# Rescheduling the attention-phase side work: 24 slots per batch, split-off square reductions, and moved engines and scratch for the norm and hi/lo steps

A Trainium2 kernel in raw Bass, reviewed for correctness before it was run.

## The reference

~~~python
import numpy as np
import jax
import jax.numpy as jnp
def _softmax(x, axis=-1):
    return jax.nn.softmax(x, axis=axis)
def _gelu(x):
    return jax.nn.gelu(x, approximate=True)
def _silu(x):
    return jax.nn.silu(x)
def _sigmoid(x):
    return jax.nn.sigmoid(x)
def _layernorm(x, axis=-1, eps=1e-05):
    m = jnp.mean(x, axis=axis, keepdims=True)
    v = jnp.var(x, axis=axis, keepdims=True)
    return (x - m) / jnp.sqrt(v + eps)
def _scatter_add(tgt, idx, src, axis=0):
    return tgt.at[idx].add(src)
def _segment_sum(src, seg, n):
    return jax.ops.segment_sum(src, seg, n)
kernel_name = 'mk_cond_resid_d2_seqx_r4_64bf8c'
def setup_inputs(seed: int=0):
    np.random.seed(seed)
    _w = jnp.asarray
    def _rec_inputs():
        import jax
        import jax.numpy as jnp
        _rk = jax.random.key(seed)
        x = -0.0003929 + 0.9999 * jax.random.normal(jax.random.fold_in(_rk, 1), (16, 256, 512), jnp.float32)
        _lenS = 256 - jax.random.randint(jax.random.fold_in(_rk, 7), (16,), 0, max(1, 256 // 4) + 1, jnp.int32)
        _lenS2 = 256 - jax.random.randint(jax.random.fold_in(_rk, 8), (16,), 0, max(1, 256 // 4) + 1, jnp.int32)
        cond_2048 = 0.00782532 + 1.00527 * jax.random.normal(jax.random.fold_in(_rk, 11), (16, 512), jnp.float32)
        return (x, cond_2048)
    x, cond_2048 = _rec_inputs()
    def _L0_cond_setup():
        import jax, jax.numpy as jnp
        import numpy as np
        HEADS = 16
        EPS = 1e-06
        def _rms_norm(x, g):
            xf = x.astype(jnp.float32)
            y = xf * jax.lax.rsqrt(jnp.mean(xf * xf, axis=-1, keepdims=True) + EPS)
            return y.astype(x.dtype) * g
        key = jax.random.key(seed)
        ks = jax.random.split(key, 6)
        b, n, dim, emb_dim = (4, 512, 512, 512)
        d_head = dim // HEADS
        return {'x': jax.random.normal(ks[0], (b, n, dim), jnp.float32), 'emb': jax.random.normal(ks[1], (b, 1, emb_dim), jnp.float32), 'W_emb': jax.random.normal(ks[2], (emb_dim, 2 * dim), jnp.float32) * emb_dim ** (-0.5), 'b_emb': jnp.zeros((2 * dim,), jnp.float32), 'g_norm': jnp.ones((dim,), jnp.float32), 'W_qkv': jax.random.normal(ks[3], (dim, 3 * dim), jnp.float32) * dim ** (-0.5), 'g_q': jnp.ones((d_head,), jnp.float32), 'g_k': jnp.ones((d_head,), jnp.float32), 'W_out': jax.random.normal(ks[4], (dim, dim), jnp.float32) * dim ** (-0.5)}
    _L0_cond_all = _L0_cond_setup()
    _L0_cond_in = {k: v for k, v in _L0_cond_all.items() if k in ('W_emb', 'b_emb', 'g_norm', 'W_qkv', 'g_q', 'g_k', 'W_out')}
    del _L0_cond_all
    def _L1_cond_setup():
        import jax, jax.numpy as jnp
        import numpy as np
        B, T, D = (16, 128, 512)
        key = jax.random.key(seed)
        k0, k1, k2, k3 = jax.random.split(key, 4)
        scale = 1.0 / np.sqrt(D)
        return {'initial_state': jax.random.normal(k0, (B, D), jnp.float32), 'inputs': jax.random.normal(k1, (B, T, D), jnp.float32), 'W_ih': jax.random.normal(k2, (D, 3 * D), jnp.float32) * scale, 'W_hh': jax.random.normal(k3, (D, 3 * D), jnp.float32) * scale, 'b_ih': jnp.zeros((3 * D,), jnp.float32), 'b_hh': jnp.zeros((3 * D,), jnp.float32)}
    _L1_cond_all = _L1_cond_setup()
    _L1_cond_in = {k: v for k, v in _L1_cond_all.items() if k in ('W_ih', 'W_hh', 'b_ih', 'b_hh')}
    del _L1_cond_all
    return {'x': x, 'cond_2048': cond_2048, 'L0_cond_W_emb': _L0_cond_in['W_emb'], 'L0_cond_b_emb': _L0_cond_in['b_emb'], 'L0_cond_g_norm': _L0_cond_in['g_norm'], 'L0_cond_W_qkv': _L0_cond_in['W_qkv'], 'L0_cond_g_q': _L0_cond_in['g_q'], 'L0_cond_g_k': _L0_cond_in['g_k'], 'L0_cond_W_out': _L0_cond_in['W_out'], 'L1_cond_W_ih': _L1_cond_in['W_ih'], 'L1_cond_W_hh': _L1_cond_in['W_hh'], 'L1_cond_b_ih': _L1_cond_in['b_ih'], 'L1_cond_b_hh': _L1_cond_in['b_hh']}
def reference(x, cond_2048, L0_cond_W_emb, L0_cond_b_emb, L0_cond_g_norm, L0_cond_W_qkv, L0_cond_g_q, L0_cond_g_k, L0_cond_W_out, L1_cond_W_ih, L1_cond_W_hh, L1_cond_b_ih, L1_cond_b_hh):
    import jax
    import jax.numpy as jnp
    def _L0_cond_ref(x, emb, W_emb, b_emb, g_norm, W_qkv, g_q, g_k, W_out):
        import jax, jax.numpy as jnp
        import numpy as np
        HEADS = 16
        EPS = 1e-06
        def _rms_norm(x, g):
            xf = x.astype(jnp.float32)
            y = xf * jax.lax.rsqrt(jnp.mean(xf * xf, axis=-1, keepdims=True) + EPS)
            return y.astype(x.dtype) * g
        b, n, dim = x.shape
        h = HEADS
        d = dim // h
        scale_shift = emb @ W_emb + b_emb
        scale, shift = jnp.split(scale_shift, 2, axis=-1)
        xn = _rms_norm(x, g_norm) * (1.0 + scale) + shift
        qkv = xn @ W_qkv
        qkv = qkv.reshape(b, n, 3, h, d)
        q, k, v = jnp.moveaxis(qkv, 2, 0)
        q = jnp.swapaxes(q, 1, 2)
        k = jnp.swapaxes(k, 1, 2)
        v = jnp.swapaxes(v, 1, 2)
        q = _rms_norm(q, g_q)
        k = _rms_norm(k, g_k)
        logits = jnp.einsum('bhqd,bhkd->bhqk', q, k) * d ** (-0.5)
        attn = jax.nn.softmax(logits, axis=-1)
        o = jnp.einsum('bhqk,bhkd->bhqd', attn, v)
        o = jnp.swapaxes(o, 1, 2).reshape(b, n, dim)
        return o + o @ W_out
    def _L1_cond_ref(initial_state, inputs, W_ih, W_hh, b_ih, b_hh):
        import jax, jax.numpy as jnp
        import numpy as np
        B, T, D = (16, 128, 512)
        def cell(h, x):
            gi = x @ W_ih + b_ih
            gh = h @ W_hh + b_hh
            i_r, i_z, i_n = jnp.split(gi, 3, axis=-1)
            h_r, h_z, h_n = jnp.split(gh, 3, axis=-1)
            r = jax.nn.sigmoid(i_r + h_r)
            z = jax.nn.sigmoid(i_z + h_z)
            n = jnp.tanh(i_n + r * h_n)
            h_new = (1.0 - z) * n + z * h
            return (h_new, h_new)
        xs = jnp.swapaxes(inputs, 0, 1)
        _, hs = jax.lax.scan(cell, initial_state, xs)
        return jnp.swapaxes(hs, 0, 1)
    x = x + _L0_cond_ref(x, cond_2048[:, None, :], L0_cond_W_emb, L0_cond_b_emb, L0_cond_g_norm, L0_cond_W_qkv, L0_cond_g_q, L0_cond_g_k, L0_cond_W_out)
    x = x + _L1_cond_ref(cond_2048, x, L1_cond_W_ih, L1_cond_W_hh, L1_cond_b_ih, L1_cond_b_hh)
    return x
_drawn_inputs = setup_inputs
def setup_inputs(seed=0):
    import zlib
    import numpy as np
    out = dict(_drawn_inputs(seed))
    spreads = {'L0_cond_b_emb': (0.0, 0.1),
     'L0_cond_g_norm': (1.0, 0.2),
     'L0_cond_g_q': (1.0, 0.6),
     'L0_cond_g_k': (1.0, 0.6),
     'L1_cond_b_ih': (0.0, 0.311),
     'L1_cond_b_hh': (0.0, 0.499)}
    factors = {}
    for name, (base, spread) in spreads.items():
        noise = np.random.default_rng([zlib.crc32(name.encode()), seed]).standard_normal(out[name].shape)
        drawn = base * np.exp(spread * noise) if base else spread * noise
        out[name] = jnp.asarray(drawn.astype(out[name].dtype))
    for name, factor in factors.items():
        out[name] = (out[name] * factor).astype(out[name].dtype)
    return out
~~~

## The kernel before

This version passed the check below.

Parts that the change does not touch are left out, as marked.

~~~python
from contextlib import ExitStack
import concourse.bass as bass
from concourse import mybir
F32 = mybir.dt.float32
F32R = mybir.dt.float32r
BF16 = mybir.dt.bfloat16
ALU = mybir.AluOpType
ACT = mybir.ActivationFunctionType
AXX = mybir.AxisListType.X
NB = 16
T = 256
D = 512
NH = 16
DH = 32
KC = 4
ST = 8
NT = T // ST
EPS = 1e-6
ADDR = 16512
class Sem:
    def __init__(self, handle):
        self.h = handle
# ... lines 23 to 26 left out
class Queues:
    def __init__(self):
        self.q = {}
    def put(self, engine, fn, waits, sem, k):
        tok = sem.up(k) if sem is not None else None
        self.q.setdefault(engine, []).append((list(waits), fn, sem, k))
        return tok
    def emit(self, engine, eng):
# ... lines 35 to 46 left out
def cond_resid_kernel(nc, x, cond, W_emb, b_emb, g_norm, W_qkv, g_q, g_k, W_out, W_ih, W_hh, b_ih, b_hh, out):
    gscr = nc.dram_tensor("gscr", [NT, 128, 4, 5, 128], F32, kind="Internal").ap()
    xscr = nc.dram_tensor("xscr", [T, NB, D], F32, kind="Internal").ap()
    with ExitStack() as ctx:
        def sem(name):
            return Sem(ctx.enter_context(nc.semaphore(name)))
        Q = Queues()
        def pe(fn, *waits, inc=None):
            return Q.put("pe", fn, waits, inc, 1)
        def dve(fn, *waits, inc=None):
            return Q.put("dve", fn, waits, inc, 1)
        def act(fn, *waits, inc=None):
            return Q.put("act", fn, waits, inc, 1)
        before = [None]
        def pool(fn, *waits, inc):
            before[0] = Q.put("pool", fn, [before[0], *waits], inc, 1)
            return before[0]
        def dma(dst, src, *waits, inc):
            return Q.put("sp", lambda e: e.dma_start(dst, src), waits, inc, 16)
        arena = ctx.enter_context(nc.sbuf_tensor("arena", [128, 207 * 1024 // 4], F32))
# ... lines 67 to 117 left out
        V = sb("V", [128, 2, 2, D])
# ... lines 119 to 121 left out
        P = sb("P", [128, 2, 4, T])
        PT = sb("PT", [128, 4, 2, 128])
# ... lines 124 to 162 left out
        GI = [GI0, GI1]
# ... lines 164 to 171 left out
        ps = ctx.enter_context(nc.psum_tensor("ps", [128, 8, 512], F32))
# ... lines 173 to 176 left out
        pM = ps[:, 7, :]
        (s_lc, s_lwe, s_lw, s_lwo, s_x, s_xr, s_id, s_cT, s_cTs, s_ss, s_aff, s_ws, s_wi, s_ssx, s_rx, s_xs, s_xT, s_xn,
         s_xh, s_xlo, s_qkv, s_raw, s_sq, s_red, s_rq, s_nrm, s_qT, s_qTs, s_kTs, s_kst, s_qst, s_v, s_S, s_mx, s_ex, s_ri,
         s_rb, s_P, s_pa, s_pd, s_rT, s_pv, s_o, s_op, s_x1) = (
            sem(n) for n in ("s_lc s_lwe s_lw s_lwo s_x s_xr s_id s_cT s_cTs s_ss s_aff s_ws s_wi s_ssx s_rx s_xs s_xT s_xn "
                             "s_xh s_xlo s_qkv s_raw s_sq s_red s_rq s_nrm s_qT s_qTs s_kTs s_kst s_qst s_v s_S s_mx s_ex s_ri "
                             "s_rb s_P s_pa s_pd s_rT s_pv s_o s_op s_x1").split())
        s_xo = [sem("s_xo0"), sem("s_xo1")]
        xtok = {}
        def x_load(b):
            xtok["x"] = dma(xb, x[b].rearrange("(i p) d -> p i d", p=128), xtok.get("xT"), inc=s_x)
        x_load(0)
        dma(cnat, cond, inc=s_lc)
        dma(vnat[0:8, :], b_emb.rearrange("(c p) -> c p", p=128), inc=s_lc)
        dma(vnat[8:12, :], g_norm.rearrange("(c p) -> c p", p=128), inc=s_lc)
        for j in range(4):
            dma(vnat[12:13, 32 * j:32 * j + 32], g_q.rearrange("(o p) -> o p", o=1), inc=s_lc)
            t_cs = dma(vnat[13:14, 32 * j:32 * j + 32], g_k.rearrange("(o p) -> o p", o=1), inc=s_lc)
        t_we = dma(wemb, W_emb.rearrange("(c p) n -> p c n", p=128), inc=s_lwe)
        t_wl = [dma(wstage[:, :, g * D:(g + 1) * D], W_qkv[:, g * D:(g + 1) * D].rearrange("(c p) n -> p c n", p=128), inc=s)
                for g, s in ((1, s_lw), (0, sem("s_lw0")), (2, sem("s_lw2")))]
        t_wo = dma(wout, W_out.rearrange("(c p) n -> p c n", p=128), inc=s_lwo)
        t_id0 = pool(lambda e: e.memset(ident, 0.0), inc=s_id)
        t_id = pool(lambda e: e.affine_select(out=ident, in_=ident, compare_op=ALU.not_equal, fill=1.0,
                                              base=0, pattern=[[-1, 128]], channel_multiplier=1), t_id0, inc=s_id)
        t_idr = pool(lambda e: e.tensor_copy(identr, ident), t_id, inc=s_id)
        t_mh = pool(lambda e: e.memset(mh, -0.5), inc=s_id)
        def x_square(b):
            for i in range(2):
                r = sqn[0] % 2
                sqn[0] += 1
                xtok["ssx"] = act(lambda e, i=i, r=r: e.activation(sq[:, r, :], xb[:, i, :], ACT.Square,
                                                                   accum_out=ssx[:, i:i + 1]),
                                  xtok["x"], sqfree.get(r), xtok.get("rx"), inc=s_ssx)
                sqfree[r] = xtok["ssx"]
            t = pool(lambda e: e.tensor_scalar(msx, ssx, 1.0 / D, EPS, ALU.mult, ALU.add),
                     xtok["ssx"], xtok.get("rx"), inc=s_rx)
            xtok["rx"] = pool(lambda e: e.tensor_tensor(rx, msx, mh[:, 0:2], ALU.pow),
                              t, t_mh, xtok.get("xs"), inc=s_rx)
        def x_scale(b):
            for i in range(2):
                xtok["xs"] = dve(lambda e, i=i: e.tensor_scalar(xb[:, i, :], xb[:, i, :], rx[:, i:i + 1], None, ALU.mult),
                                 xtok["rx"], inc=s_xs)
        misc = {"free": []}
        def x_transpose(b, half):
            v = pM.rearrange("p (c t) -> p c t", c=2)
            waits = [xtok["xs"], t_id, *misc["free"]]
            for k in range(2):
                for i in range(2):
                    c = 2 * half + k
                    last = k == 1 and i == 1
                    tok = pe(lambda e, k=k, i=i, c=c: e.transpose(v[:, k, 128 * i:128 * i + 128],
                                                                  xb[:, i, 128 * c:128 * c + 128], ident),
                             *waits, inc=s_xT if last else None)
            if half:
                xtok["xT"] = tok
            for k in range(2):
                c = 2 * half + k
                xtok["xf"] = dve(lambda e, k=k, c=c: e.tensor_scalar(xf[:, c, :], v[:, k, :], Aff[:, c, b:b + 1],
                                                                     Shf[:, c, b:b + 1], ALU.mult, ALU.add),
                                 tok, t_aff, xtok.get(("xl", c)), inc=s_xn)
            misc["free"] = [xtok["xf"]]
            h = slice(2 * half, 2 * half + 2)
            t = act(lambda e: e.copy(xh[:, h, :], xf[:, h, :]), xtok["xf"], xtok.get("qkv"), inc=s_xh)
            xtok["xn"] = dve(lambda e: e.tensor_tensor(xl[:, h, :], xf[:, h, :], xh[:, h, :].bitcast(F32), ALU.subtract),
                             t, xtok.get("qkv"), inc=s_xlo)
            xtok[("xl", 2 * half)] = xtok[("xl", 2 * half + 1)] = xtok["xn"]
        sqn = [0]
        sqfree = {}
        rawn = [0]
        rawfree = {}
        redfree = {}
        gtok = {}
        ready = {}
        stok = {}
        used = {}
        def project(b, i, g):
            waits = [xtok["xn"], t_ws[g], *misc["free"]]
            m = slice(128 * i, 128 * i + 128)
            n = slice(g * D, (g + 1) * D)
            for c in range(KC):
                for k, (xp, wp) in enumerate(((xh, wqh), (xl, wqh), (xh, wql))):
                    tok = pe(lambda e, c=c, k=k, xp=xp, wp=wp: e.matmul(pM, xp[:, c, m], wp[:, c, n],
                                                                        start=(c == 0 and k == 0),
                                                                        stop=(c == KC - 1 and k == 2)),
                             *waits, inc=s_qkv if (c, k) == (KC - 1, 2) else None)
            xtok["qkv"] = tok
            if g == 2:
                t = act(lambda e: e.copy(V[:, b % 2, i, :], pM), tok, used.get(("pv", b - 2)), inc=s_v)
                ready.setdefault(b, []).append(t)
                misc["free"] = [t]
                return
            r = rawn[0] % 2
            rawn[0] += 1
            t1 = act(lambda e: e.copy(raw[:, r, :], pM), tok, rawfree.get(r), inc=s_raw)
            z = sqn[0] % 2
            sqn[0] += 1
            t2 = act(lambda e: e.activation(sq[:, z, :], pM, ACT.Square), tok, sqfree.get(z), inc=s_sq)
            misc["free"] = [t1, t2]
            t3 = dve(lambda e: e.tensor_reduce(ssq[:, r, :], sq[:, z, :].rearrange("p (h d) -> p h d", d=DH), AXX,
                                               ALU.add), t2, redfree.get(r), inc=s_red)
            sqfree[z] = t3
            t4 = pool(lambda e: e.tensor_scalar(msq[:, r, :], ssq[:, r, :], 1.0 / DH, EPS, ALU.mult, ALU.add),
                      t3, redfree.get(r), inc=s_rq)
            t5 = pool(lambda e: e.tensor_tensor(rq[:, r, :], msq[:, r, :], mh, ALU.pow), t4, t_mh,
                      redfree.get(("n", r)), inc=s_rq)
            redfree[r] = t5
            gtok[(b, i, g)] = (r, t1, t5)
        def normalize(b, i, g):
            r, t1, t5 = gtok[(b, i, g)]
            rv = raw[:, r, :].rearrange("p (h d) -> p h d", d=DH)
            t6 = dve(lambda e: e.tensor_tensor(rv, rv, rq[:, r, :].unsqueeze(2).to_broadcast([128, NH, DH]), ALU.mult),
                     t1, t5, inc=s_nrm)
            redfree[("n", r)] = t6
            gtok[(b, i, g)] = (r, t6)
        def turn(b, i, g):
            r, t6 = gtok.pop((b, i, g))
            v = pM.rearrange("p (c t) -> p c t", c=KC)
            waits = [t6, t_id, *misc["free"]]
            for c in range(KC):
                tok = pe(lambda e, c=c: e.transpose(v[:, c, :], raw[:, r, 128 * c:128 * c + 128], ident),
                         *waits, inc=s_qT if c == KC - 1 else None)
            rawfree[r] = tok
            if g == 0:
                t = dve(lambda e: e.tensor_scalar(qh[:, i, :, :], v, gqs, None, ALU.mult), tok, t_gq, stok.get("q"), inc=s_qTs)
                t = dve(lambda e: e.scalar_tensor_tensor(out=ql[:, i, :, :], in0=v, scalar=gqs, in1=qh[:, i, :, :].bitcast(F32),
                                                         op0=ALU.mult, op1=ALU.subtract), t, stok.get("q"), inc=s_qTs)
            else:
                t = act(lambda e: e.copy(kh[:, i, :, :], v), tok, stok.get("k"), inc=s_kTs)
                t = dve(lambda e: e.tensor_tensor(kl[:, i, :, :], v, kh[:, i, :, :].bitcast(F32), ALU.subtract), t,
                        stok.get("k"), inc=s_kTs)
            misc["free"] = [t]
            gtok[("t", g)] = t
        def stack(b, g):
            for r in range(4):
                src = ((qh, ql)[r // 2], (kh, kl)[r % 2])[g]
                for j in range(4):
                    t = dma(st[b % 2][1 - g][32 * r:32 * r + 32, j].bitcast(F32), src[32 * j:32 * j + 32].bitcast(F32), gtok[("t", g)],
                            used.get(("S", b - 2)), *t_pre, inc=(s_qst, s_kst)[g])
            stok["qk"[g]] = t
            ready.setdefault(b, []).append(t)
        NU = NB * 8
        at = {}
        def unit(U):
            return U // 8, U % 4, (U % 8) // 4
        def a_scores(U):
# ... lines 323 to 325 left out
            for j in range(4):
                tok = pe(lambda e, j=j: e.matmul(pS[e2][:, j, :], qst[:, j, i, c, :], kst[:, j, :, c, :],
                                                 start=True, stop=True),
                         *ready[b], at.get(("ex", U - 2)), inc=s_S if j == 3 else None)
            at[("S", U)] = tok
            if U % 8 == 7:
                used[("S", b)] = tok
            at[("mx", U)] = dve(lambda e: e.tensor_reduce(nmx[:, e2, :], pS[e2], AXX, ALU.max, negate=True),
                                tok, at.get(("ex", U - 2)), inc=s_mx)
        def a_exp(U):
            e2 = U % 2
            for j in range(4):
                tok = act(lambda e, j=j: e.activation(P[:, e2, j, :], pS[e2][:, j, :], ACT.Exp, bias=nmx[:, e2, j:j + 1],
                                                      accum_out=rsum[:, e2, j:j + 1]),
                          at[("mx", U)], at.get(("T", U - 2), bt["bn"]), at.get(("ri", U - 2)), inc=s_ex if j == 3 else None)
            at[("ex", U)] = tok
        def a_turn(U):
# ... lines 343 to 347 left out
            for j in range(4):
                for k in range(2):
                    tok = pe(lambda e, j=j, k=k: e.transpose(pP[:, j, k, :], P[:, e2, j, 128 * k:128 * k + 128], ident),
                             at[("ex", U)], at.get(("pa", U - 1)), at.get(("pd", U - 1)),
                             inc=s_P if (j, k) == (3, 1) else None)
            at[("T", U)] = tok
            at[("rT", U)] = pe(lambda e: e.transpose(pR[e2], rB[:, e2, :], ident), at[("rb", U)],
                               at.get(("rc", U - 1)), at.get(("o", U - 1)), inc=s_rT)
            at[("pa", U)] = act(lambda e: e.copy(PT[:, 0:2, :, :], pP[:, 0:2, :, :]), at[("T", U)], at.get(("pv", U - 1)),
                                inc=s_pa)
            at[("pd", U)] = dve(lambda e: e.tensor_copy(PT[:, 2:4, :, :], pP[:, 2:4, :, :]), at[("T", U)],
                                at.get(("pv", U - 1)), inc=s_pd)
            at[("rc", U)] = act(lambda e: e.copy(rTs[:, e2, :], pR[e2]), at[("rT", U)], at.get(("o", U - 2)), inc=s_pa)
        def a_out(U):
            b, c, i = unit(U)
            e2 = U % 2
            for k in range(2):
                for j in range(4):
                    h = 4 * c + j
                    tok = pe(lambda e, j=j, k=k, h=h: e.matmul(pO[e2][32 * j:32 * j + 32, :],
                                                               V[:, b % 2, k, 32 * h:32 * h + 32], PT[:, j, k, :],
                                                               start=(k == 0), stop=(k == 1)),
                             at[("rc", U)], at[("pd", U)], at.get(("o", U - 1)),
                             inc=s_pv if (j, k) == (3, 1) else None)
            at[("pv", U)] = tok
            if U % 8 == 7:
                used[("pv", b)] = tok
            at[("o", U)] = dve(lambda e: e.tensor_tensor(oT[:, b % 2, c, 128 * i:128 * i + 128], pO[e2], rTs[:, e2, :],
                                                         ALU.mult),
                               tok, at[("rc", U)], used.get(("op", b - 2, i)), inc=s_o)
        def r_load(b):
            xtok["r"] = dma(xres, x[b].rearrange("(i p) d -> p i d", p=128), used.get(("x1", b - 1)), inc=s_xr)
        def out_proj(b, i):
            waits = [at[("o", 8 * b + 4 * i + 3)], t_wi, *misc["free"]]
            for c in range(KC):
                tok = pe(lambda e, c=c: e.matmul(pM, oT[:, b % 2, c, 128 * i:128 * i + 128], wout[:, c, :],
                                                 start=(c == 0), stop=(c == KC - 1)),
                         *waits, inc=s_op if c == KC - 1 else None)
            used[("op", b, i)] = tok
            t = dve(lambda e: e.tensor_tensor(x1s[:, i, :], pM, xres[:, i, :], ALU.add), tok, xtok["r"],
                    used.get(("xo", i)), inc=s_x1)
            misc["free"] = [t]
            if i:
                used[("x1", b)] = t
            used[("xo", i)] = dma(xscr[128 * i:128 * i + 128, b, :], x1s[:, i, :], t, inc=s_xo[i])
        x_square(0)
        x_scale(0)
        for c in range(KC):
            t_cT = pe(lambda e, c=c: e.transpose(pM[:, NB * c:NB * c + NB], cnat[:, 128 * c:128 * c + 128],
                                                 ident[0:NB, 0:NB]), t_cs, t_id)
        t_vT = pe(lambda e: e.transpose(pM[:, 128:142], vnat, ident[0:14, 0:14]), t_cs, inc=s_cT)
        t_vTs = dve(lambda e: e.tensor_copy(vT, pM[:, 128:142]), t_vT, inc=s_cTs)
        t_cTs = dve(lambda e: e.tensor_copy(condT, pM[:, 0:KC * NB].rearrange("p (c b) -> p c b", c=KC)),
                    t_vT, inc=s_cTs)
        pss = ps[:, 6, 0:2 * KC * NB].rearrange("p (m b) -> p m b", b=NB)
        for m in range(2 * KC):
            for c in range(KC):
                t_ss = pe(lambda e, m=m, c=c: e.matmul(pss[:, m, :], wemb[:, c, 128 * m:128 * m + 128], condT[:, c, :],
                                                       start=(c == 0), stop=(c == KC - 1)),
                          t_cTs, t_we, inc=s_ss if (m, c) == (2 * KC - 1, KC - 1) else None)
        t_a = dve(lambda e: e.tensor_tensor(Aff, pss[:, 0:KC, :], vT[:, 0:KC].unsqueeze(2).to_broadcast([128, KC, NB]),
                                            ALU.add), t_ss, t_vTs, inc=s_aff)
        dve(lambda e: e.tensor_tensor(Shf, pss[:, KC:2 * KC, :], vT[:, KC:2 * KC].unsqueeze(2).to_broadcast([128, KC, NB]),
                                      ALU.add), inc=s_aff)
        t_gq0 = dve(lambda e: e.tensor_scalar(gqs, vT[:, 12:13], float(DH) ** -0.5, None, ALU.mult), inc=s_aff)
        t_gq = dve(lambda e: e.tensor_tensor(gqs, gqs, vT[:, 13:14], ALU.mult), t_gq0, inc=s_aff)
        t_aff = dve(lambda e: e.scalar_tensor_tensor(out=Aff, in0=Aff, scalar=1.0,
                                                     in1=vT[:, 8:12].unsqueeze(2).to_broadcast([128, KC, NB]),
                                                     op0=ALU.add, op1=ALU.mult), t_a, inc=s_aff)
        misc["free"] = [t_cTs]
        t_ws = {}
        for k, g in enumerate((1, 0, 2)):
            n = slice(g * D, (g + 1) * D)
            t = act(lambda e, n=n: e.copy(wqh[:, :, n], wstage[:, :, n]), t_wl[k], inc=s_ws)
            t_ws[g] = dve(lambda e, n=n: e.tensor_tensor(wql[:, :, n], wstage[:, :, n], wqh[:, :, n].bitcast(F32), ALU.subtract),
                          t, inc=s_ws)
            if k == 0:
                x_transpose(0, 0)
                x_transpose(0, 1)
                x_load(1)
        t_pre = [t_ws[2], t_ss]
        for c in range(KC):
            t_wi = dve(lambda e, c=c: e.tensor_tensor(wout[:, c, 128 * c:128 * c + 128], wout[:, c, 128 * c:128 * c + 128],
                                                      ident, ALU.add), t_wo, t_id, inc=s_wi)
        x_square(1)
        project(0, 0, 1)
        project(0, 1, 1)
        normalize(0, 0, 1)
        turn(0, 0, 1)
        project(0, 0, 0)
        normalize(0, 1, 1)
        turn(0, 1, 1)
        stack(0, 1)
        project(0, 1, 0)
        normalize(0, 0, 0)
        turn(0, 0, 0)
        project(0, 0, 2)
        normalize(0, 1, 0)
        turn(0, 1, 0)
        stack(0, 0)
        project(0, 1, 2)
        x_scale(1)
        x_transpose(1, 0)
        x_transpose(1, 1)
        def slots(b):
            n, m = b + 1, b + 2
            s = {k: [] for k in range(16)}
            def place(k, f, *a):
                s[k].append(lambda: f(*a))
            if m < NB:
                place(0, x_load, m)
            if n < NB:
                order = [(0, 1), (1, 1), (0, 0), (1, 0)]
                for k, (i, g) in enumerate(order):
                    place(2 * k + 2, normalize, n, i, g)
                    place(2 * k + 3, turn, n, i, g)
                    place(2 * k, project, n, i, g)
                place(5, stack, n, 1)
                place(9, stack, n, 0)
                place(8, project, n, 0, 2)
                place(10, project, n, 1, 2)
            if b:
                place(1, out_proj, b - 1, 1)
            place(3, r_load, b)
            place(11 if n < NB else 9, out_proj, b, 0)
            if m < NB:
                place(6, x_square, m)
                place(10, x_scale, m)
                place(12, x_transpose, m, 0)
                place(14, x_transpose, m, 1)
            if m == NB:
                place(13, b_load)
            if n == NB:
                place(0, b_weights)
                place(4, b_first)
                for g in range(3):
                    place(3 + 2 * g, b_split, g)
                place(11, first_turn)
                for g in range(3):
                    place(12 + g, first_gate, g)
            return s
        (s_bl, s_bb, s_bz, s_b0, s_bn, s_bias, s_lwh, s_1T, s_1c, s_g, s_gb, s_gh, s_gx, s_rn, s_z, s_tr, s_u, s_w, s_n, s_d,
         s_tz, s_h, s_hc, s_og) = (
            sem(n) for n in ("s_bl s_bb s_bz s_b0 s_bn s_bias s_lwh s_1T s_1c s_g s_gb s_gh s_gx s_rn s_z s_tr s_u s_w s_n s_d "
                             "s_tz s_h s_hc s_og").split())
        s_xl, s_st, s_gl, s_out = ([sem(f"{n}{e}") for e in range(2)] for n in ("s_xl", "s_st", "s_gl", "s_out"))
        s_lwi = [sem(f"s_lwi{g}") for g in range(3)]
        s_wsp = sem("s_wsp")
        bt = {}
        t_P = []
        F = [ps[:, 3, :], ps[:, 4, :], ps[:, 5, :]]
        ffree = {}
        gn = [0]
        x_v = xscr.rearrange("(t s) b d -> t (s b) d", s=ST)
        def t_xo(tt):
            i = tt // (NT // 2)
            return (s_xo[i], s_xo[i].n)
        def load_x1(tt):
            bt[("xl", tt)] = dma(x1n[tt % 2], x_v[tt], t_xo(tt), *bt["E"], bt.get(("1T", tt - 2)), inc=s_xl[tt % 2])
        def f_turn(tt, bank=F[2], free=()):
            v = bank.rearrange("p (c t) -> p c t", c=KC)
            for c in range(KC):
                tok = pe(lambda e, c=c: e.transpose(v[:, c, :], x1n[tt % 2][:, 128 * c:128 * c + 128], ident),
                         bt[("xl", tt)], bt.get(("1c", tt - 1)), *(free or t_P), inc=s_1T if c == KC - 1 else None)
            bt[("1T", tt)] = tok
            t = act(lambda e: e.copy(x1h[:, tt % 2, :, :], v), tok, bt["wi"], bt.get(("gi", tt - 2)), inc=s_1c)
            bt[("1c", tt)] = dve(lambda e: e.tensor_tensor(x1l[:, tt % 2, :, :], v, x1h[:, tt % 2, :, :].bitcast(F32),
                                                           ALU.subtract), t, bt.get(("gi", tt - 2)), inc=s_1c)
            if 2 <= tt + 2 < NT:
                load_x1(tt + 2)
        def f_gate(tt, g, h, c):
# ... lines 519 to 523 left out
            n = slice(256 * h, 256 * h + 256)
            for m, (xp, wp) in enumerate(((x1h, wih_h), (x1l, wih_h), (x1h, wih_l))):
                tok = pe(lambda e, m=m, xp=xp, wp=wp: e.matmul(F[k][:, n], xp[:, tt % 2, c, :],
                                                               wp[:, c, g * D + 256 * h:g * D + 256 * h + 256],
                                                               start=(c == 0 and m == 0), stop=(c == KC - 1 and m == 2)),
                         bt[("1c", tt)], bt["wl"], *ffree.get(k, t_P), inc=s_g if last and m == 2 else None)
            if last:
                ffree[k] = [store_gate(tt, g, F[k], tok)]
        def store_gate(tt, g, bank, tok):
            e2 = tt % 2
            k = 4 if g == 2 else 2 + g
            t = t1 = dve(lambda e: e.tensor_tensor(nat[e2][:, k, :], bank, bias[:, g * D:(g + 1) * D], ALU.add),
                         tok, bt["bias"], bt.get(("st", tt - 2)), used[("op", NB - 1, 1)] if e2 else None, inc=s_gb)
            put = [4]
# ... lines 538 to 549 left out
            return t1
        def first_turn():
            load_x1(0)
            load_x1(1)
            f_turn(0, pM, misc["free"])
            misc["free"] = [bt[("1c", 0)]]
        def first_gate(g):
            waits = [bt[("1c", 0)], bt["wl"], *misc["free"]]
            for c in range(KC):
                for m, (xp, wp) in enumerate(((x1h, wih_h), (x1l, wih_h), (x1h, wih_l))):
                    tok = pe(lambda e, c=c, m=m, xp=xp, wp=wp: e.matmul(pM, xp[:, 0, c, :], wp[:, c, g * D:(g + 1) * D],
                                                                        start=(c == 0 and m == 0),
                                                                        stop=(c == KC - 1 and m == 2)),
                             *waits, inc=s_g if (c, m) == (KC - 1, 2) else None)
            misc["free"] = [store_gate(0, g, pM, tok)]
        def load_g(tt):
            v = gscr[tt].rearrange("(s b) j g f -> j b s (g f)", s=ST)
            w = xscr.rearrange("(t s) b (j f) -> t j b s f", s=ST, j=4)
            g = GI[tt % 2].bitcast(F32)
            waits = [bt[("gz", tt % 2)], *bt.get(("used", tt - 2), [])]
            for j in range(4):
                dma(g[32 * j:32 * j + 16, :, 5, :], w[tt, j], t_xo(tt), *waits, inc=s_gl[tt % 2])
            for j in range(4):
                bt[("gl", tt)] = dma(g[32 * j:32 * j + 16, :, 0:5, :].rearrange("p s g f -> p s (g f)"), v[j],
                                     bt[("st", tt)], *waits, inc=s_gl[tt % 2])
        def b_load():
            t_E = bt["E"] = [stok["k"], stok["q"], xtok["qkv"], *rawfree.values(), *sqfree.values()]
            t_hz = pool(lambda e: e.memset(hG, 0.0), *t_E, inc=s_bz)
            bt[("gz", 0)] = pool(lambda e: e.memset(GI[0].bitcast(F32), 0.0), inc=s_bz)
            for j in range(4):
                bt["h0"] = dma(hG[32 * j:32 * j + 16, 1, :], cond[:, 128 * j:128 * j + 128], t_hz, inc=s_b0)
            for j in range(4):
                bt["wh"] = dma(whh[32 * j:32 * j + 32, :, :],
                               W_hh[128 * j:128 * j + 128, :].rearrange("(c f) n -> f c n", c=KC), *t_E, inc=s_lwh)
        def b_weights():
            for g in range(3):
                n = slice(g * D, (g + 1) * D)
                bt[("wi", g)] = dma(wst[:, :, n], W_ih[:, n].rearrange("(c p) n -> p c n", p=128), used[("S", NB - 2)],
                                    inc=s_lwi[g])
            bt["wi"] = bt[("wi", 2)]
        def b_split(g):
            n = slice(g * D, (g + 1) * D)
            t = act(lambda e: e.copy(wih_h[:, :, n], wst[:, :, n]), bt[("wi", g)], inc=s_wsp)
            bt["wl"] = dve(lambda e: e.tensor_tensor(wih_l[:, :, n], wst[:, :, n], wih_h[:, :, n].bitcast(F32), ALU.subtract),
                           t, inc=s_wsp)
        def b_bias_load():
            dma(bias, b_ih.rearrange("(o n) -> o n", o=1).to_broadcast([128, 3 * D]), inc=s_bl)
            bt["bl"] = dma(bhh, b_hh.rearrange("(o n) -> o n", o=1).to_broadcast([128, 3 * D]), inc=s_bl)
            t_bz = pool(lambda e: e.memset(rest[0], 0.0), inc=s_bz)
            for k in range(3):
                bt["bb"] = dma(rest[0][32 * k:32 * k + 4, :], b_hh[2 * D:3 * D].rearrange("(j f) -> j f", j=4), t_bz, inc=s_bb)
        def b_bias():
# ... lines 602 to 604 left out
            for k in range(3):
                t = dve(lambda e, k=k: e.tensor_copy(parts[k], rest[k]), t, inc=s_bn)
                if k < 2:
                    t = dve(lambda e, k=k: e.tensor_tensor(rest[k + 1], rest[k], parts[k], ALU.subtract), t, inc=s_bn)
            t = dve(lambda e: e.memset(bsum, 0.0), t, inc=s_bn)
            t2 = dve(lambda e: e.memset(selb, 0.0), t, inc=s_bn)
            for k in range(3):
                q = slice(32 * k, 32 * k + 32)
                dve(lambda e, q=q, k=k: e.tensor_copy(bsum[q, :], parts[k][q, :]), t2, inc=s_bn)
                bt["bn"] = dve(lambda e, q=q, k=k: e.tensor_copy(selb[q, :].rearrange("p (j m) -> p j m", j=4),
                                                                 ident[q, 32 * k:32 * k + 4].unsqueeze(2)
                                                                 .to_broadcast([32, 4, 32])), t2, inc=s_bn)
        def b_first():
            bt[("hc", -1, 0)] = bt[("hc", -1, 1)] = dve(lambda e: e.transpose(hT, hG[:, 1, :]), bt["h0"], inc=s_hc)
            bt[("h", -1)] = bt["h0"]
        b_bias_load()
        b_bias()
        a_scores(0)
        a_exp(0)
        for U in range(NU):
            b = U // 8
            s = slots(b)
            u = U % 8
            if U + 1 < NU:
                a_scores(U + 1)
            if U:
                a_out(U - 1)
            if U + 1 < NU:
                a_exp(U + 1)
            for f in s[2 * u]:
                f()
            a_turn(U)
            for f in s[2 * u + 1]:
                f()
        a_out(NU - 1)
        t_P[:] = [at[("ex", NU - 1)], at[("pa", NU - 1)], at[("pd", NU - 1)], at[("o", NU - 1)],
                  used[("S", NB - 1)]]
        def inject(t):
            for k in range(2):
                pe(lambda e, k=k: e.matmul(ps[:, 0, 0:128], identr, GI[(t // ST) % 2][:, t % ST, 2 * k, :], start=(k == 0),
                                           stop=False, skip_group_check=True),
                   bt[("gl", t // ST)], bt.get(("v", t - 1)), *(t_P if t == 0 else [t_idr]))
            pe(lambda e: e.matmul(ps[:, 0, 128:256], selb, bsum, start=False, stop=False, skip_group_check=True), bt["bn"])
            for k in range(2):
                pe(lambda e, k=k: e.matmul(ps[:, 1, 0:128], identr, GI[(t // ST) % 2][:, t % ST, 2 * k + 1, :], start=(k == 0),
                                           stop=False, skip_group_check=True), bt.get(("tz", t - 1)))
        whg = whh.rearrange("p c (g n) -> p c g n", g=3)
        p_n = ps[:, 0, 128:256]
        def step(t, fill):
# ... lines 654 to 657 left out
            for c in range(KC):
                for j in range(4):
                    t_rn = pe(lambda e, c=c, j=j: e.matmul(ps[32 * j:32 * j + 32, 0, 0:256], hT[:, 32 * c:32 * c + 32],
                                                           whg[:, c, 0:3:2, 128 * j:128 * j + 128],
                                                           start=False, stop=(c == KC - 1), skip_group_check=True),
                              bt[("hc", t - 1, c // 2)], bt["wh"], inc=s_rn if (c, j) == (KC - 1, 3) else None)
            for c in range(KC):
                for j in range(4):
                    t_zz = pe(lambda e, c=c, j=j: e.matmul(ps[32 * j:32 * j + 32, 1, 0:128], hT[:, 32 * c:32 * c + 32],
                                                           whg[:, c, 1, 128 * j:128 * j + 128],
                                                           start=False, stop=(c == KC - 1), skip_group_check=True),
                              inc=s_z if (c, j) == (KC - 1, 3) else None)
            bt[("tr", t)] = act(lambda e: e.activation(v_r, ps[:, 0, 0:128], ACT.Tanh, scale=0.5), t_rn, bt.get(("v", t - 1)),
                                inc=s_tr)
            k2 = [slice(64 * k, 64 * k + 64) for k in range(2)]
            tv, tw, tn, td, te, th = ([None] * 2 for _ in range(6))
            for k, q in enumerate(k2):
                tv[k] = dve(lambda e, q=q: e.scalar_tensor_tensor(out=v_v[:, q], in0=v_r[:, q], scalar=1.0, in1=p_n[:, q],
                                                                  op0=ALU.add, op1=ALU.mult), bt[("tr", t)], inc=s_u)
            bt[("v", t)] = tv[1]
            for k, q in enumerate(k2):
                tw[k] = dve(lambda e, q=q: e.scalar_tensor_tensor(out=v_w[:, q], in0=v_v[:, q], scalar=0.5, in1=gi[:, 0, q],
                                                                  op0=ALU.mult, op1=ALU.add), tv[k], bt.get(("n", t - 1)),
                            inc=s_w)
            for k, q in enumerate(k2):
                tn[k] = act(lambda e, q=q: e.activation(v_n[:, q], v_w[:, q], ACT.Tanh), tw[k], bt.get(("h", t - 1)), inc=s_n)
            bt[("n", t)] = tn[1]
            bt[("tz", t)] = act(lambda e: e.activation(v_z, ps[:, 1, 0:128], ACT.Tanh, scale=0.5), t_zz, bt.get(("h", t - 1)),
# ... lines 686 to 748 left out
_INS = ['x', 'cond_2048', 'L0_cond_W_emb', 'L0_cond_b_emb', 'L0_cond_g_norm', 'L0_cond_W_qkv', 'L0_cond_g_q',
        'L0_cond_g_k', 'L0_cond_W_out', 'L1_cond_W_ih', 'L1_cond_W_hh', 'L1_cond_b_ih', 'L1_cond_b_hh']
_OUTS = [((16, 256, 512), 'float32')]
def kernel(**inputs):
# ... lines 753 to 758 left out
    for name in _INS:
        a = _np.ascontiguousarray(inputs[name])
        arrays[f"in_{name}_dram"] = a
        args.append(nc.dram_tensor(f"in_{name}_dram", a.shape, _mybir.dt.from_np(a.dtype), kind="ExternalInput").ap())
    for i, (shape, dtype) in enumerate(_OUTS):
        dt = _mybir.dt.from_np(_np.dtype(dtype))
        args.append(nc.dram_tensor(f"out_{i}_dram", shape, dt, kind="ExternalOutput").ap())
# ... lines 766 to 770 left out
~~~

## The change

The change spreads the per-batch preparation work (projections, norms, transposes, stacking, residual output) over three slots per attention unit, driven by a `PLACES` table. The head-wise square reduction becomes its own step, `squares`, so that it can be placed apart from `project`. To balance engines, the `xl` residual moves from the Vector engine to GpSimd and the `kh` rounding copy moves from the Scalar engine to the Vector engine. `x_square` takes `x1s[:, 1, :]` as its throwaway output, which leaves `sq` to the projections alone.

~~~diff
--- before.py
+++ after.py
@@ -202,14 +202,11 @@
         t_idr = pool(lambda e: e.tensor_copy(identr, ident), t_id, inc=s_id)
         t_mh = pool(lambda e: e.memset(mh, -0.5), inc=s_id)
         def x_square(b):
             for i in range(2):
-                r = sqn[0] % 2
-                sqn[0] += 1
-                xtok["ssx"] = act(lambda e, i=i, r=r: e.activation(sq[:, r, :], xb[:, i, :], ACT.Square,
-                                                                   accum_out=ssx[:, i:i + 1]),
-                                  xtok["x"], sqfree.get(r), xtok.get("rx"), inc=s_ssx)
-                sqfree[r] = xtok["ssx"]
+                xtok["ssx"] = act(lambda e, i=i: e.activation(x1s[:, 1, :], xb[:, i, :], ACT.Square,
+                                                              accum_out=ssx[:, i:i + 1]),
+                                  xtok["x"], xtok.get("ssx"), xtok.get("rx"), used.get(("xo", 1)), inc=s_ssx)
             t = pool(lambda e: e.tensor_scalar(msx, ssx, 1.0 / D, EPS, ALU.mult, ALU.add),
                      xtok["ssx"], xtok.get("rx"), inc=s_rx)
             xtok["rx"] = pool(lambda e: e.tensor_tensor(rx, msx, mh[:, 0:2], ALU.pow),
                               t, t_mh, xtok.get("xs"), inc=s_rx)
@@ -237,10 +234,10 @@
                                  tok, t_aff, xtok.get(("xl", c)), inc=s_xn)
             misc["free"] = [xtok["xf"]]
             h = slice(2 * half, 2 * half + 2)
             t = act(lambda e: e.copy(xh[:, h, :], xf[:, h, :]), xtok["xf"], xtok.get("qkv"), inc=s_xh)
-            xtok["xn"] = dve(lambda e: e.tensor_tensor(xl[:, h, :], xf[:, h, :], xh[:, h, :].bitcast(F32), ALU.subtract),
-                             t, xtok.get("qkv"), inc=s_xlo)
+            xtok["xn"] = pool(lambda e: e.tensor_tensor(xl[:, h, :], xf[:, h, :], xh[:, h, :].bitcast(F32), ALU.subtract),
+                              t, xtok.get("qkv"), inc=s_xlo)
             xtok[("xl", 2 * half)] = xtok[("xl", 2 * half + 1)] = xtok["xn"]
         sqn = [0]
         sqfree = {}
         rawn = [0]
@@ -272,8 +269,11 @@
             z = sqn[0] % 2
             sqn[0] += 1
             t2 = act(lambda e: e.activation(sq[:, z, :], pM, ACT.Square), tok, sqfree.get(z), inc=s_sq)
             misc["free"] = [t1, t2]
+            gtok[(b, i, g)] = (r, z, t1, t2)
+        def squares(b, i, g):
+            r, z, t1, t2 = gtok[(b, i, g)]
             t3 = dve(lambda e: e.tensor_reduce(ssq[:, r, :], sq[:, z, :].rearrange("p (h d) -> p h d", d=DH), AXX,
                                                ALU.add), t2, redfree.get(r), inc=s_red)
             sqfree[z] = t3
             t4 = pool(lambda e: e.tensor_scalar(msq[:, r, :], ssq[:, r, :], 1.0 / DH, EPS, ALU.mult, ALU.add),
@@ -301,9 +301,9 @@
                 t = dve(lambda e: e.tensor_scalar(qh[:, i, :, :], v, gqs, None, ALU.mult), tok, t_gq, stok.get("q"), inc=s_qTs)
                 t = dve(lambda e: e.scalar_tensor_tensor(out=ql[:, i, :, :], in0=v, scalar=gqs, in1=qh[:, i, :, :].bitcast(F32),
                                                          op0=ALU.mult, op1=ALU.subtract), t, stok.get("q"), inc=s_qTs)
             else:
-                t = act(lambda e: e.copy(kh[:, i, :, :], v), tok, stok.get("k"), inc=s_kTs)
+                t = dve(lambda e: e.tensor_copy(kh[:, i, :, :], v), tok, stok.get("k"), inc=s_kTs)
                 t = dve(lambda e: e.tensor_tensor(kl[:, i, :, :], v, kh[:, i, :, :].bitcast(F32), ALU.subtract), t,
                         stok.get("k"), inc=s_kTs)
             misc["free"] = [t]
             gtok[("t", g)] = t
@@ -384,9 +384,9 @@
                                                  start=(c == 0), stop=(c == KC - 1)),
                          *waits, inc=s_op if c == KC - 1 else None)
             used[("op", b, i)] = tok
             t = dve(lambda e: e.tensor_tensor(x1s[:, i, :], pM, xres[:, i, :], ALU.add), tok, xtok["r"],
-                    used.get(("xo", i)), inc=s_x1)
+                    used.get(("xo", i)), xtok["ssx"], inc=s_x1)
             misc["free"] = [t]
             if i:
                 used[("x1", b)] = t
             used[("xo", i)] = dma(xscr[128 * i:128 * i + 128, b, :], x1s[:, i, :], t, inc=s_xo[i])
@@ -431,61 +431,59 @@
                                                       ident, ALU.add), t_wo, t_id, inc=s_wi)
         x_square(1)
         project(0, 0, 1)
         project(0, 1, 1)
+        squares(0, 0, 1)
+        squares(0, 1, 1)
         normalize(0, 0, 1)
         turn(0, 0, 1)
         project(0, 0, 0)
+        squares(0, 0, 0)
         normalize(0, 1, 1)
         turn(0, 1, 1)
         stack(0, 1)
         project(0, 1, 0)
+        squares(0, 1, 0)
+        project(0, 0, 2)
         normalize(0, 0, 0)
         turn(0, 0, 0)
-        project(0, 0, 2)
+        project(0, 1, 2)
         normalize(0, 1, 0)
         turn(0, 1, 0)
         stack(0, 0)
-        project(0, 1, 2)
         x_scale(1)
         x_transpose(1, 0)
         x_transpose(1, 1)
+        PLACES = [
+            (0, "load"), (1, "out1"), (2, "project", 0, 1), (3, "squares", 0, 1), (4, "resid"), (5, "project", 1, 1),
+            (6, "squares", 1, 1), (6, "normalize", 0, 1), (7, "turn", 0, 1), (8, "project", 0, 0), (8, "square"),
+            (9, "squares", 0, 0), (9, "normalize", 1, 1), (10, "turn", 1, 1), (10, "stack", 1), (11, "project", 1, 0),
+            (12, "squares", 1, 0), (12, "normalize", 0, 0), (13, "turn", 0, 0), (14, "project", 0, 2),
+            (15, "normalize", 1, 0), (15, "scale"), (16, "turn", 1, 0), (16, "stack", 0), (17, "project", 1, 2),
+            (19, "out0"), (20, "rows", 0), (22, "rows", 1),
+        ]
         def slots(b):
             n, m = b + 1, b + 2
-            s = {k: [] for k in range(16)}
-            def place(k, f, *a):
-                s[k].append(lambda: f(*a))
-            if m < NB:
-                place(0, x_load, m)
-            if n < NB:
-                order = [(0, 1), (1, 1), (0, 0), (1, 0)]
-                for k, (i, g) in enumerate(order):
-                    place(2 * k + 2, normalize, n, i, g)
-                    place(2 * k + 3, turn, n, i, g)
-                    place(2 * k, project, n, i, g)
-                place(5, stack, n, 1)
-                place(9, stack, n, 0)
-                place(8, project, n, 0, 2)
-                place(10, project, n, 1, 2)
-            if b:
-                place(1, out_proj, b - 1, 1)
-            place(3, r_load, b)
-            place(11 if n < NB else 9, out_proj, b, 0)
-            if m < NB:
-                place(6, x_square, m)
-                place(10, x_scale, m)
-                place(12, x_transpose, m, 0)
-                place(14, x_transpose, m, 1)
+            s = {k: [] for k in range(24)}
+            for k, name, *a in PLACES:
+                f, c = {"load": (lambda: x_load(m), m), "square": (lambda: x_square(m), m), "scale": (lambda: x_scale(m), m),
+                        "rows": (lambda a=a: x_transpose(m, *a), m), "project": (lambda a=a: project(n, *a), n),
+                        "squares": (lambda a=a: squares(n, *a), n), "normalize": (lambda a=a: normalize(n, *a), n),
+                        "turn": (lambda a=a: turn(n, *a), n), "stack": (lambda a=a: stack(n, *a), n),
+                        "resid": (lambda: r_load(b), b), "out0": (lambda: out_proj(b, 0), b),
+                        "out1": (lambda: out_proj(b - 1, 1), b - 1)}[name]
+                if 0 <= c < NB and not (n == NB and name == "out0"):
+                    s[k].append(f)
             if m == NB:
-                place(13, b_load)
+                s[23].append(b_load)
             if n == NB:
-                place(0, b_weights)
-                place(4, b_first)
+                s[1].append(b_weights)
+                s[7].append(b_first)
                 for g in range(3):
-                    place(3 + 2 * g, b_split, g)
-                place(11, first_turn)
-                for g in range(3):
-                    place(12 + g, first_gate, g)
+                    s[4 + 3 * g].append(lambda g=g: b_split(g))
+                    s[18 + g].append(lambda g=g: first_gate(g))
+                s[14].append(lambda: out_proj(b, 0))
+                s[17].append(first_turn)
             return s
         (s_bl, s_bb, s_bz, s_b0, s_bn, s_bias, s_lwh, s_1T, s_1c, s_g, s_gb, s_gh, s_gx, s_rn, s_z, s_tr, s_u, s_w, s_n, s_d,
          s_tz, s_h, s_hc, s_og) = (
             sem(n) for n in ("s_bl s_bb s_bz s_b0 s_bn s_bias s_lwh s_1T s_1c s_g s_gb s_gh s_gx s_rn s_z s_tr s_u s_w s_n s_d "
@@ -621,21 +619,21 @@
         b_bias()
         a_scores(0)
         a_exp(0)
         for U in range(NU):
-            b = U // 8
-            s = slots(b)
-            u = U % 8
+            s, u = slots(U // 8), U % 8
             if U + 1 < NU:
                 a_scores(U + 1)
+            for f in s[3 * u]:
+                f()
             if U:
                 a_out(U - 1)
             if U + 1 < NU:
                 a_exp(U + 1)
-            for f in s[2 * u]:
+            for f in s[3 * u + 1]:
                 f()
             a_turn(U)
-            for f in s[2 * u + 1]:
+            for f in s[3 * u + 2]:
                 f()
         a_out(NU - 1)
         t_P[:] = [at[("ex", NU - 1)], at[("pa", NU - 1)], at[("pd", NU - 1)], at[("o", NU - 1)],
                   used[("S", NB - 1)]]
~~~

## The check

The check is the build for the chip, then a run in the instruction-level simulator with its race detector on. The run must end, and the outputs must be finite and agree with the reference within bounds. The ways it can end:

A. it passes
B. a data race: two accesses to the same memory (SBUF, PSUM or DRAM) that nothing orders, a PSUM bank conflict among them
C. a semaphore race: a wait that different increments can meet, or an increment or clear that is not ordered with a wait and can change what the wait sees
D. deadlock or hang: instructions wait on each other for ever, whether the build finds the cycle, the simulator stops, or the run times out
E. NaN or inf turns up in an output or on the way
F. wrong values: finite, but they differ from the reference by more than the check allows
G. a read of memory that was never written or still holds another tile's data, or an access out of bounds
H. the build refuses the kernel: no space, an operand or instruction that the hardware rules do not allow, or a check of the builder such as low-precision accumulation
I. the chip stops the program with an error

## The review, before the run

**Scratch in `x1s[:, 1, :]` (least trusted).** There are three kinds of user: the ACT squares, the DVE write in `out_proj(·, 1)`, and the DMA to `xscr`.
- The ACT op waits `xtok.get("ssx")` for its own previous write and `used.get(("xo", 1))` for the DMA. The DMA waited on the DVE write, so that write is covered too.
- The DVE write waits the old DMA and now `xtok["ssx"]`.
- In block b, out1 runs at slot 1 and the square at slot 8. The next out1 is at slot 1 of b+1, so every pair is ordered.
- At b=0 no DMA exists yet and None is right.

The doubt is aliasing. `x_square(0)` now writes `x1s` at the very start, where formerly the first write came in `out_proj(0, 0)`. The arena layout is not shown. `t_pre = [t_ws[2], t_ss]` guards `st`, which suggests the weight staging lies under `st`. `bt["bn"]` guards `P`, which suggests the bias temporaries lie under `P`. Nothing shown puts a prologue buffer under `x1s`.

**`xl` on GpSimd.** Both inputs and the output are in SBUF, so the PSUM ban does not apply.
- It waits the ACT `xh` copy and `qkv`. The `pool` helper chains each op to the one before, so the second half's token covers the first.
- `project` waits `xtok["xn"]`.
- The next `xf` write waits `xtok[("xl", c)]`, now a cross-engine wait. The ACT read of `xf` precedes it through `t`.
- `s_xlo` has one incrementing engine. A float32r output from GpSimd already exists in `identr`.

**`kh` on DVE.** The copy waits `tok` and `stok.get("k")`, and `kl` waits the copy. `misc["free"] = [t]` is the last DVE read of `pM`. `stack` waits `gtok[("t", 1)]`, which covers both row halves by DVE order. `s_kTs` is now incremented by DVE only.

**`squares` split.** `sqn` advances only in `project`, so z equals r.
- Slots: project 2, 5, 8, 11 (r = 0, 1, 0, 1); squares 3, 6, 9, 12; normalize 6, 9, 12, 15; turn 7, 10, 13, 16.
- The project at slot 8 reuses r=0 after the turn at 7 set `rawfree[0]` and the squares at 3 set `sqfree[0]`.
- The project at slot 11 reuses r=1 after the turn at 10 and the squares at 6.
- `rq[:, 0]` is rewritten by the squares at 9, after the normalize at 6. `rq[:, 1]` is rewritten at 12, after the normalize at 9.
- The prologue keeps the same order. The `gtok` tuples go four, three, two fields and match their unpacking.

**PSUM bank 7.** Every `pM` user after the first prologue transposes waits `misc["free"]` and replaces it with its own readers, and `squares` touches no PSUM. No ACT and DVE reads of `pM` overlap.

**Tokens against slots.**
- out1 at slot 1 follows `a_out(U - 1)`, so `o` of unit 7 exists. out0 at slot 19, or slot 14 in the last batch, follows `a_out` of unit 3.
- `V` writes at 14 and 17 find `("pv", n - 2)`, set in unit 0.
- `ready[n]` is complete at slot 17, before `a_scores` in unit 7 reads it.
- Rows at 20 and 22 overwrite `xh`/`xl` after the last projection at 17.
- `r_load(b)` at 4 waits `x1` of b-1 from slot 1.

**Last batches.** `b_load` at slot 23 of b=14 follows every use in `bt["E"]`. `used[("S", 14)]` comes from scores issued after slot 17, so the PE has finished with the projection weights. `first_turn` at 17 follows `out_proj(15, 0)` at 14, so `t_xo(0)` reads 16 × 16 = 256. Gates follow at 18, 19 and 20.

**Deadlock.** Each visible wait names a token made earlier in Python order and each queue keeps that order, so a sequential schedule exists.

**Closures and numerics.** `a=a` and `g=g` bind per entry; m, n and b belong to each `slots` call. The arithmetic is unchanged; only engines and times differ.

Chances: A 86, B 6, C 1, D 1, E 1, F 2, G 1, H 2, I 0.
Forecast: A

## The result

The version passed the check.

## An earlier try

An earlier version of this change failed with a data race:

~~~text
RaceCondition: Single-core race (core 0)
WRITE(sq_91) without proper synchronization with prior op WRITE(sq_91) which is Activation instruction #49, but this WRITE is only synchronized with Activation instructions through #41.
Prior Instruction I-29830 : ACT Activation wait:S[s_red]>=5 out=[dt.float32@sq_91_set:[[1024, 128], [1, 512]]] in=[dt.float32@ps_set+3584:[[4096, 128], [1, 512]], 0, 1, 0] func=ActivationFunctionType.Square  update:S[s_sq]++1
Current Instruction I-29835 : ACT Activation out=[dt.float32@sq_91_set:[[1024, 128], [1, 512]], dt.float32@ssx_56_set+1:[[2, 128], [1, 1]]] in=[dt.float32@xb_84_set+512:[[1024, 128], [1, 512]], 0, 1, 0] func=ActivationFunctionType.Square  update:S[s_ssx]++1
~~~

From that version to this one:

~~~diff
--- before.py
+++ after.py
@@ -197,24 +197,21 @@
                 for g, s in ((1, s_lw), (0, sem("s_lw0")), (2, sem("s_lw2")))]
         t_wo = dma(wout, W_out.rearrange("(c p) n -> p c n", p=128), inc=s_lwo)
         t_id0 = pool(lambda e: e.memset(ident, 0.0), inc=s_id)
         t_id = pool(lambda e: e.affine_select(out=ident, in_=ident, compare_op=ALU.not_equal, fill=1.0,
                                               base=0, pattern=[[-1, 128]], channel_multiplier=1), t_id0, inc=s_id)
         t_idr = pool(lambda e: e.tensor_copy(identr, ident), t_id, inc=s_id)
         t_mh = pool(lambda e: e.memset(mh, -0.5), inc=s_id)
         def x_square(b):
             for i in range(2):
-                r = sqn[0] % 2
-                sqn[0] += 1
-                xtok["ssx"] = act(lambda e, i=i, r=r: e.activation(sq[:, r, :], xb[:, i, :], ACT.Square,
-                                                                   accum_out=ssx[:, i:i + 1]),
-                                  xtok["x"], sqfree.get(r), xtok.get("rx"), inc=s_ssx)
-                sqfree[r] = xtok["ssx"]
+                xtok["ssx"] = act(lambda e, i=i: e.activation(x1s[:, 1, :], xb[:, i, :], ACT.Square,
+                                                              accum_out=ssx[:, i:i + 1]),
+                                  xtok["x"], xtok.get("ssx"), xtok.get("rx"), used.get(("xo", 1)), inc=s_ssx)
             t = pool(lambda e: e.tensor_scalar(msx, ssx, 1.0 / D, EPS, ALU.mult, ALU.add),
                      xtok["ssx"], xtok.get("rx"), inc=s_rx)
             xtok["rx"] = pool(lambda e: e.tensor_tensor(rx, msx, mh[:, 0:2], ALU.pow),
                               t, t_mh, xtok.get("xs"), inc=s_rx)
         def x_scale(b):
             for i in range(2):
                 xtok["xs"] = dve(lambda e, i=i: e.tensor_scalar(xb[:, i, :], xb[:, i, :], rx[:, i:i + 1], None, ALU.mult),
                                  xtok["rx"], inc=s_xs)
         misc = {"free": []}
@@ -382,19 +379,19 @@
             xtok["r"] = dma(xres, x[b].rearrange("(i p) d -> p i d", p=128), used.get(("x1", b - 1)), inc=s_xr)
         def out_proj(b, i):
             waits = [at[("o", 8 * b + 4 * i + 3)], t_wi, *misc["free"]]
             for c in range(KC):
                 tok = pe(lambda e, c=c: e.matmul(pM, oT[:, b % 2, c, 128 * i:128 * i + 128], wout[:, c, :],
                                                  start=(c == 0), stop=(c == KC - 1)),
                          *waits, inc=s_op if c == KC - 1 else None)
             used[("op", b, i)] = tok
             t = dve(lambda e: e.tensor_tensor(x1s[:, i, :], pM, xres[:, i, :], ALU.add), tok, xtok["r"],
-                    used.get(("xo", i)), inc=s_x1)
+                    used.get(("xo", i)), xtok["ssx"], inc=s_x1)
             misc["free"] = [t]
             if i:
                 used[("x1", b)] = t
             used[("xo", i)] = dma(xscr[128 * i:128 * i + 128, b, :], x1s[:, i, :], t, inc=s_xo[i])
         x_square(0)
         x_scale(0)
         for c in range(KC):
             t_cT = pe(lambda e, c=c: e.transpose(pM[:, NB * c:NB * c + NB], cnat[:, 128 * c:128 * c + 128],
                                                  ident[0:NB, 0:NB]), t_cs, t_id)
~~~

## Which parts matter

Each of these was run through the same check:

- the change without its part at lines 206 to 242 (from `r = sqn[0] % 2`) of the kernel before: failed with a data race ("RaceCondition: Single-core race (core 0) / WRITE(sq_91) without proper synchronization with prior op WRITE(sq_91) which is Activation instruction #49, but this WRITE is only synchronized with Activation instructions through #41. / Prior Instruction I-29923 : ACT Activation wait:S[s_red]>=5 out=[dt.float32@sq_91_set:[[1024, 128], [1, 512]]] in=[dt.float32@ps_set+3584:[[4096, 128], [1, 512]], 0, 1, 0] func=ActivationFunctionType.Square  update:S[s_sq]++1")
- the change without its part at lines 388 to 435 (from `used.get(("xo", i)), inc=s_x1)`) of the kernel before: was refused by the build ("ValueError: too many values to unpack (expected 3) /   line 762, in kernel: cond_resid_kernel(nc, *args) /   line 435, in cond_resid_kernel: normalize(0, 0, 1)")

## Why

**The `sq` ring is where the evidence decides.** Splitting `squares` from `project` opens a window. `project` takes a buffer with `z = sqn[0] % 2`, but `sqfree[z] = t3` is set only when `squares` runs. Before the change the reduce stood inside `project`, so no other user could fall between. Now the table puts `(8, "project", 0, 0), (8, "square")` ahead of `(9, "squares", 0, 0)`.

In the earlier try `x_square` still drew from the same counter:
- `x_square(0)` and `x_square(1)` take counts 0 to 3.
- The prologue's four g = 1 and g = 0 projections take 4 to 7.
- In block 0 the projections at slots 2, 5 and 8 take 8, 9 and 10, so the one at slot 8 writes buffer 0.
- `x_square(2)` then takes 11 (buffer 1) and 12 (buffer 0).

The report fits. The prior write comes from bank 7 (`ps_set+3584`) and waits `S[s_red]>=5`. Four prologue reduces plus slot 3 of block 0 make five. The second write carries `ssx_56_set+1`, hence i = 1. Its `sqfree[0]` was still that fifth reduce, so nothing covered the projection's square.

Ordering the two writes alone would not have helped: the reduce at slot 9 comes later in code order and waits `t2` and `redfree.get(r)`, neither of which holds it before the second write, so it could read squares of `x` (not run).

The passing version takes `x_square` off the ring and gives it `x1s[:, 1, :]`, which `out_proj(·, 1)` also uses. Leaving out the first part of the change (the `x_square` edit and the `xl` move together) brought the same race back.

**The new scratch.** The ACT square waits `used.get(("xo", 1))`, the store that reads `x1s[:, 1, :]`. That store comes from slot 1 and the square runs at slot 8; no other printed wait orders the two, so dropping it should race (not run). The reverse order has `xtok["ssx"]` in `out_proj`. That wait looks implied already: `x_scale` on DVE waits `rx`, which waits `ssx`, and it precedes the next `out_proj(·, 1)` in DVE order (not run).

**Tuple stages.** `project` leaves four fields in `gtok`, and `squares` turns them into three. Without the part that adds the first two prologue calls and the `xtok["ssx"]` wait, the build stops with "too many values to unpack (expected 3)" at `normalize(0, 0, 1)`.

**Slots against `a_out`.** `a_out(U - 1)` runs between slots 3u and 3u+1. `out1` at slot 1 needs `o` of the previous block's unit 7, made just before it; at slot 0 the key would be missing. In the last block `out_proj(b, 0)` at 14 follows `a_out` of unit 3, issued between slots 12 and 13. It precedes `first_turn` at 17, so `t_xo(0)` reads 16 × 16 = 256. In the opposite order the load would wait for 240 and could miss the last batch (not run).

**Moved engines.** `xl` on Pool waits the ACT copy and the old `qkv`, and the next `xf` write waits it through `("xl", c)`. The `kh` copy is followed on DVE by `kl`, which waits it, and `misc["free"]` keeps the last read of `pM`.

**Not settled.** No run isolates the `xl` move, the `kh` move or the `xtok["ssx"]` wait. The arena layout is left out, so freedom from aliasing rests on the pass alone.

## On a chip

The pass does not show that the new schedule is any faster. The Trainium skill's "GPSIMD Engine Reference" measures a two-input elementwise add there at about half the Vector engine's speed, with SBUF interfaces shared with that engine, so the cost of moving `xl` stays open until a run on a chip.

## The review in hindsight

The forecast was right. What carried it was taking the three users of `x1s[:, 1, :]` in pairs and naming a wait for each, together with "`sqn` advances only in `project`, so z equals r" and the slot list that follows. Those lines close the very ring that raced in the earlier try.

There is one real gap. The review never says why `x_square` had to leave `sq`. It notes that the project at slot 8 reuses buffer 0 after the squares at slot 3. It also places the square at slot 8, but does not conclude that, with the reduce at 9, a shared ring would be overwritten there. It ranked a hidden overlap under `x1s` as the main doubt instead, which no run isolates. The table and `sqfree[z] = t3` in `squares` were enough to see that, with this table, `x_square` could not go on drawing from the two-buffer ring as before.

It names the `xtok["ssx"]` wait in `out_proj` for the square and the later DVE write, which is right. By reading, the path through `x_scale` orders that pair as well.

## What to carry to other kernels

When a producer and its consumer are split into separately scheduled steps, a buffer's "free" token that is recorded in the consumer's step stays stale between the two. List every other user of that ring that can be issued in the window, count the ring index through the prologue, and either keep such users out or give them their own buffer. A borrowed scratch then needs waits both ways, including one on any DMA that still reads it.
